# A change to a kernel

A Trainium2 kernel in raw Bass. Each change is traced through the code before it is run; then its result is given, and at the end why.

## The inputs

The reference program's inputs, by name, type and shape:

~~~text
x: float32 [8, 512, 256]
ctx_1024: float32 [8, 1024, 256]
mask_BxSxS2_bk0: bool [8, 512, 1024]
L0_xattn_w_q: float32 [256, 256]
L0_xattn_w_k: float32 [256, 256]
L0_xattn_w_v: float32 [256, 256]
L0_xattn_w_o: float32 [256, 256]
L0_ffn_w_router: float32 [256]
L0_ffn_W_qkv: float32 [768, 256]
L0_ffn_W_out: float32 [256, 256]
L0_ffn_g1: float32 [256]
L0_ffn_g2: float32 [256]
L0_ffn_W1: float32 [682, 256]
L0_ffn_W2: float32 [682, 256]
L0_ffn_W3: float32 [256, 682]
~~~

## The kernel

This version passes the check below. Parts that the changes do not touch are left out, as marked.

~~~python
from contextlib import ExitStack
import concourse.bass as bass
from concourse import mybir
P = 128
B = 8
S = 512
SK = 1024
D = 256
H = 16
HD = D // H
HV = HD + 1
KC = D // P
QT = S // P
KT = SK // P
WORDS = SK // 4
M2 = 2
H8 = H // M2
G = 4
HG = H // G
STEPS = G * KT
N_PAIR = 3
CAP = 128
DFF = 682
FT = 6
BIG = 2.0 ** 30
DEN_LOW, DEN_HIGH = 2.0 ** -60, 2.0 ** 60
LN_EPS = 1e-5
RMS_EPS = 1e-6
F32 = mybir.dt.float32
BF16 = mybir.dt.bfloat16
U8 = mybir.dt.uint8
I32 = mybir.dt.int32
ALU = mybir.AluOpType
ACT = mybir.ActivationFunctionType
AX = mybir.AxisListType
MISC = 7
BANK_FIRST = {"xT0": 0, "xT1": 1, "K00": 2, "K01": 4, "Q0": 5, "valid": MISC}
BANK_LAST = {"wo": 0, "rows": 0, "spread": 4, "rank0": 4, "rank1": 4, "rank2": 4, "rank3": 4, "gather": 0, "hidT": 7, "k,q": 0, "v": 7, "pv": 7, "wout": 0,
             "hid2T": 1, "flag": 6, "u0": 7, "w0": 0, "u1": 1, "w1": 2, "down": 3}
FS_STEP = 17
PE_SLOT = [("P", "K00:1", 0, False), ("F", "wo0", 1, False), ("F", "wo1", 2, False), ("P", "V0", 3, True),
# ... lines 42 to 45 left out
           ("F", "pv", 20, False), ("P", "V3", 21, False), ("F", "wout", 22, False), ("P", "K10", 23, False), ("F", "hid2T", 24, False),
           ("F", "u0", 25, False), ("F", "w0", 26, False), ("F", "u1", 27, False), ("F", "w1", 28, False),
           ("F", "down:0", 29, False), ("F", "down:1", 30, False), ("X", "K00:0", 31, False)]
ACT_SLOT = [("P", "K00", 0), ("P", "K11", 5), ("F", "spread", 6), ("P", "xT0", 7), ("P", "xT1", 8), ("F", "hidT", 14),
            ("F", "v", FS_STEP), ("F", "fs", FS_STEP), ("P", "K01", 19), ("P", "differ", 21), ("P", "K10", 23), ("F", "hid2T", 24),
            ("F", "u0", 25), ("F", "u1", 27)]
DVE_ORDER = [("A", "norm3"), ("F", "wo0"), ("F", "wo1"), ("P", "V0"), ("F", "y"), ("P", "stats"), ("P", "xn"), ("F", "order0"),
             ("F", "order1"), ("N", "norm0"), ("F", "order2"), ("F", "order3"), ("P", "Q0"), ("P", "V1"), ("F", "selected"), ("P", "Q1"),
             ("F", "base"), ("F", "q"), ("N", "norm1a"), ("F", "k"), ("N", "norm1b"), ("P", "V2"), ("F", "pv"), ("P", "V3"), ("F", "wout"),
             ("N", "norm2"), ("F", "u0"), ("F", "w0"), ("F", "u1"), ("F", "w1"), ("F", "down")]
PE_SLOT_0 = [("I", "V0", 0, False), ("I", "V1", 1, False), ("I", "K10", 2, False),
             ("I", "V2", 3, False), ("I", "K11", 4, False), ("I", "V3", 5, False), ("I", "Q1", 6, False), ("P", "K00:0", 8, False),
# ... lines 58 to 67 left out
POOL_ORDER = [("F", "var"), ("P", "var"), ("F", "scatter"), ("F", "rms0"), ("F", "causal"), ("F", "rms1"), ("P", "differ"), ("F", "add")]
PE_FFN = ["wo", "spread", "gather", "hidT", "k,q", "v", "fs", "pv", "wout", "hid2T", "flag", "u0", "u1", "w0",
          "w1", "down:0", "down:1"]
ACT_FFN = ["rows", "hidT", "v", "fs", "hid2T", "u0", "u1"]
DVE_FFN = ["wo", "score", "rank0", "rank1", "rank2", "rank3", "gather", "check all", "k,q", "last base", "pv", "wout", "check", "u0", "u1", "w0", "w1",
           "down"]
POOL_FFN = ["root", "rms0", "causal", "rms1", "add"]
SPARE = { "spread": 13, "gather": 14, "hidT": 10, "pv": 14, "wout": 6, "hid2T": 10}
SPARE_FIRST = 18
SPARE_Q0 = 2
PE_FFN_MAX = ["wo0", "wo1", "spread", "gather", "hidT", "kq", "v", "sc0", "sc1", "sc2", "sc3", "pT0", "pT1", "pT2", "pT3",
              "pv", "wout", "hid2T", "u0", "w0", "u1", "w1", "down"]
ACT_FFN_MAX = ["spread", "hidT", "v", "exp0", "exp1", "pT0", "pT1", "pT2", "pT3", "hid2T", "u0", "u1"]
DVE_FFN_MAX = ["wo0", "wo1", "y", "rank0", "rank1", "rank2", "rank3", "gather", "base", "kq", "sc0", "sc1", "soft0", "sc2", "sc3", "soft1",
               "pv", "wout", "u0", "w0", "u1", "w1", "down"]
POOL_FFN_MAX = ["var", "rms0", "rms1", "add"]
def program(nc, io, out):
    with ExitStack() as top:
        sb = lambda name, shape, dt=F32: top.enter_context(nc.sbuf_tensor(name, shape, dt))
        sem = lambda name: top.enter_context(nc.semaphore(name))
        pair_bank = [top.enter_context(nc.psum_tensor(f"pair_bank{i}", [P, 2, 512], F32)) for i in range(N_PAIR)]
        o_bank = top.enter_context(nc.psum_tensor("o_bank", [P, 512], F32))
        m_bank = top.enter_context(nc.psum_tensor("m_bank", [P, 512], F32))
        bank = [pair_bank[i // 2][:, i % 2] for i in range(2 * N_PAIR)] + [o_bank[:], m_bank[:]]
        ident = sb("ident", [P, P])
        ones_col = sb("ones_col", [P, 1])
        iota_r = sb("iota_r", [P, CAP])
        before = sb("before", [P, QT, S], BF16)
        block_of = sb("block_of", [P, H8])
        parity = sb("parity", [P, 2])
        causal = sb("causal", [P, CAP])
        neg_half = sb("neg_half", [P, QT])
        wq, wk, wv = (sb(n, [P, KC, D]) for n in ("wq_sb", "wk_sb", "wv_sb"))
        wo = sb("wo", [P, KC, D])
        wqkv = sb("wqkv", [P, KC, 3 * D])
        wout = sb("wout", [P, KC, D])
        w1, w2 = (sb(n, [P, KC, FT * P]) for n in ("w1", "w2"))
        w3 = sb("w3", [P, FT, D])
        wr_b, g1_b, g2_b = (sb(n, [P, D]) for n in ("wr_b", "g1_b", "g2_b"))
        valid = sb("valid", [P, B, KT])
        all_valid = sb("all_valid", [P, KT])
        ctx_in = sb("ctx_in", [P, KC, SK])
        x_in = sb("x_in", [P, QT, D])
        mask_in = sb("mask_in", [P, QT, SK], U8)
        mask_words = mask_in[:].rearrange("p t k -> p (t k)").bitcast(I32)
        k_sb = [sb(f"k_sb{i}", [P, M2, SK]) for i in range(2)]
        q_sb = [sb(f"q_sb{i}", [P, M2, 2, S]) for i in range(2)]
        va = [sb(f"va{i}", [P, KT, H * HV + 16]) for i in range(2)]
        probs = [sb(f"probs{i}", [P, HG, S]) for i in range(2)]
# ... lines 117 to 119 left out
        xn = sb("xn", [P, QT, D])
        xn_t = sb("xn_t", [P, KC, S])
        o_blk = sb("o_blk", [P, S])
        o_nrm = sb("o_nrm", [P, S])
        o_t = sb("o_t", [P, KC, S])
        inv_all = sb("inv_all", [P, B * G, S // 32])
        x1 = sb("x1", [P, QT, D])
# ... lines 127 to 141 left out
        in_order = nc.dram_tensor("in_order", [CAP, D + 1], F32, kind="Internal").ap()
# ... lines 143 to 145 left out
        hid = sb("hid", [P, D])
        hid_t = sb("hid_t", [P, KC, CAP])
        hid2_t = sb("hid2_t", [P, KC, CAP])
        k_f = sb("k_f", [P, M2, CAP])
        q_f = sb("q_f", [P, M2, 2, CAP])
        v_s = sb("v_s", [P, H * HV + 16])
        p_f = sb("p_f", [P, HG, M2, 2, CAP])
        p_head = lambda h: p_f[:, h % H8 // 2, h // H8, h % 2]
        inv_f = sb("inv_f", [P, B, S // 32])
        f_nrm = sb("f_nrm", [P, KC, QT, 32])
        os_t = sb("os_t", [P, KC, CAP])
        att = sb("att", [P, D])
        half_tanh = [sb(f"half_tanh{r}", [P, 3 * P]) for r in range(2)]
        silu2 = [sb(f"silu2{r}", [P, 3 * P]) for r in range(2)]
        gate = sb("gate", [P, FT, P])
        differs = sb("differs", [P, B])
        checks = sb("checks", [P, 3])
        flags = sb("flags", [1, 3])
        flags_i = sb("flags_i", [1, 1], I32)
        w_in = {n: sem(f"{n}_in") for n in ("wk", "wv", "wq", "ffn_w", "rows", "ctx_half")}
        before_set, spare_done = sem("before_set"), sem("spare_done")
        consts, w_zero, w_perm, valid_ready, valid_t = (
            sem("consts"), sem("w_zero"), sem("w_perm"), sem("valid_ready"), sem("valid_t"))
        ctx_ready, ctx_free, x_ready, x_free = sem("ctx_ready"), sem("ctx_free"), sem("x_ready"), sem("x_free")
        mask_ready, mask_free, differ_ready = sem("mask_ready"), sem("mask_free"), sem("differ_ready")
        var_ready, rstd_ready, xn_ready, xT_sb = sem("var_ready"), sem("rstd_ready"), sem("xn_ready"), sem("xT_sb")
        k_sb_ready, v_sb_ready, q_sb_ready = sem("k_sb_ready"), sem("v_sb_ready"), sem("q_sb_ready")
        bank_free = [sem(f"bank_free{i}") for i in range(8)]
        done = {n: sem(f"{n}_done") for n in (
            "K", "V", "xT", "Q", "wo", "spread", "gather", "hidT", "kq", "v", "sc", "pT", "pv", "wout", "hid2T", "u",
            "w", "down", "flag")}
# ... lines 177 to 187 left out
        tanh_ready, tanh_free, gate_ready, delta_ready = (
            sem("tanh_ready"), sem("tanh_free"), sem("gate_ready"), sem("delta_ready"))
        base_ready, base_stored, checks_ready = sem("base_ready"), sem("base_stored"), sem("checks_ready")
        by_head = lambda t: t[:, 0:H * HV].rearrange("p (h c) -> p h c", c=HV)
        def load_ctx(sp, b):
            sp.wait_ge(ctx_free, 2)
            sp.sem_inc(ctx_free, -2)
            sp.dma_start(ctx_in[:], io["ctxT"][b].rearrange("(c p) k -> p c k", p=P)).then_inc(ctx_ready, 16)
        def load_x(sp, b):
            sp.wait_ge(x_free, 1)
            sp.sem_inc(x_free, -1)
            sp.dma_start(x_in[:], io["x"][b].rearrange("(t p) d -> p t d", p=P)).then_inc(x_ready, 16)
        def load_residual(sp, b):
            sp.wait_ge(x1_free, 1)
            sp.sem_inc(x1_free, -1)
            sp.dma_start(x1[:], io["x"][b].rearrange("(t p) d -> p t d", p=P)).then_inc(xres_in, 16)
        def load_mask(sp, b):
            sp.wait_ge(mask_free, 1)
            sp.sem_inc(mask_free, -1)
            sp.dma_start(mask_in[:], io["mask"][b].rearrange("(t p) k -> p t k", p=P)).then_inc(mask_ready, 16)
        def store(sp, b):
            sp.wait_ge(base_ready, 1)
            sp.sem_inc(base_ready, -1)
            sp.dma_start(out[b].rearrange("(t p) d -> p t d", p=P), base[:]).then_inc(base_stored, 16)
        def load_selected(sp, n):
            sp.wait_ge(rows_placed, 16 * QT * (n + 1))
            sp.dma_start(x_tok[:], in_order[:]).then_inc(xtok_in, 16)
        def transposes(dst, srcs):
            for n, src in enumerate(srcs):
                last = nc.tensor.transpose(dst[:, n * P:(n + 1) * P], src, ident[:])
            return last
        strips = [slice(j, j + 32) for j in range(0, P, 32)]
        def product(dst, pairs, begins=True, ends=True):
            for n, (a, c) in enumerate(pairs):
                for j in strips:
                    last = nc.tensor.matmul(dst[j], a[:, j], c, start=(begins and n == 0),
                                            stop=(ends and n == len(pairs) - 1))
            return last
        def share(part, n):
            return range(n) if part is None else range(part * n // 2, (part + 1) * n // 2)
        def spare_products(n, dst):
            for k in range(n):
                last = nc.tensor.matmul(dst, before[:, 0, 0:P], before[:, 1], start=True, stop=True)
            return last
        def take_bank(pe, i):
            pe.wait_ge(bank_free[i], 1)
            pe.sem_inc(bank_free[i], -1)
            return bank[i]
        def pe_project(pe, stage, i, part=None):
# ... lines 237 to 271 left out
        def pe_ffn(pe, stage, i, part=None):
# ... lines 273 to 306 left out
            elif stage == "hidT":
                pe.wait_ge(hid_ready, 1)
                pe.sem_inc(hid_ready, -1)
                dst = take_bank(pe, i)
                transposes(dst, [hid[:, c * P:(c + 1) * P] for c in range(KC)]).then_inc(done["hidT"], 1)
            elif stage in ("q", "k"):
                if stage == "q":
# ... lines 314 to 330 left out
            elif stage == "kq":
# ... lines 332 to 334 left out
                for n, first in enumerate((D, D + P, 0, P)):
                    last = product(dst[:, n * CAP:(n + 1) * CAP],
                                   [(wqkv[:, c, first:first + P], hid_t[:, c]) for c in range(KC)])
                last.then_inc(done["kq"], 1)
            elif stage == "v":
                dst = take_bank(pe, i)
                product(dst[:, 0:D], [(hid_t[:, c], wqkv[:, c, 2 * D:3 * D]) for c in range(KC)]).then_inc(done["v"], 1)
            elif stage == "pv":
                pe.wait_ge(pf_causal, 1)
# ... lines 344 to 359 left out
            elif stage == "hid2T":
                pe.wait_ge(hid2_ready, 1)
                pe.sem_inc(hid2_ready, -1)
                dst = take_bank(pe, i)
                transposes(dst, [x_res[:, c * P:(c + 1) * P] for c in range(KC)]).then_inc(done["hid2T"], 1)
            elif stage in ("u0", "u1", "w0", "w1"):
                r = int(stage[1])
                if stage == "u0":
                    pe.wait_ge(hid2T_sb, 1)
                    pe.sem_inc(hid2T_sb, -1)
                w = w1 if stage[0] == "u" else w2
                dst = take_bank(pe, i)
                for f in range(3):
                    last = product(dst[:, f * P:(f + 1) * P],
                                   [(w[:, c, (3 * r + f) * P:(3 * r + f + 1) * P], hid2_t[:, c]) for c in range(KC)])
                last.then_inc(done[stage[0]], 1)
            elif stage == "down":
                pe.wait_ge(gate_ready, 2 if part is None else 1)
                pe.sem_inc(gate_ready, -2 if part is None else -1)
                dst = bank[i] if part == 1 else take_bank(pe, i)
                last = product(dst[:, 0:D], [(gate[:, f], w3[:, f]) for f in share(part, FT)], part != 1, part != 0)
                if part != 0:
                    last.then_inc(done["down"], 1)
            elif stage == "flag":
                pe.wait_ge(o_free, 1)
                pe.wait_ge(checks_ready, 1)
                pe.sem_inc(checks_ready, -1)
                nc.tensor.matmul(bank[i][0:1, 0:3], ones_col[:], checks[:], start=True, stop=True).then_inc(done["flag"], 1)
        def key_tile(b, s, r):
            m, t = s // KT // 2, s % KT
            return k_sb[b % 2][32 * r:32 * r + 32, m, t * P:(t + 1) * P]
        def query_tile(b, s, r):
            m, par = s // KT // 2, s // KT % 2
            return q_sb[b % 2][32 * r:32 * r + 32, m, par, :]
        def ring(b, s, e, after=0):
            n = STEPS * b + s + max(b - 1, 0) + (b > 0 and s > FS_STEP) + after
            return (2 * n + e) % N_PAIR
# ... lines 397 to 410 left out
        def pe_scores(pe, b, s):
            fresh = {0: 1, KT // 2: 1, 2 * KT: 2}.get(s, 0) if b == 0 else {0: 4}.get(s, 0)
            if fresh:
                pe.wait_ge(k_sb_ready, fresh)
# ... lines 415 to 444 left out
        def act_scores(act, b, s):
            for e in range(2):
                p = ring(b, s, e)
                act.wait_ge(s_ready[p], 1)
                act.sem_inc(s_ready[p], -1)
                nc.scalar.activation(probs[s % 2][:, 2 * e:2 * e + 2, :], pair_bank[p][:], ACT.Exp, scale=HD ** -0.5
                                     ).then_inc(s_free[p], 1)
# ... lines 452 to 472 left out
        def act_ffn(act, stage, i):
# ... lines 474 to 501 left out
            elif stage in ("u0", "u1"):
# ... lines 503 to 506 left out
                act.sem_inc(tanh_free, -1)
                nc.scalar.activation(half_tanh[r][:], bank[i][:, 0:3 * P], ACT.Tanh, scale=0.5).then_inc(tanh_ready, 1)
        def act_ffn_scores(act, b, s):
            for e in range(2):
                p = ring(b, s, e, 1)
                act.wait_ge(s_ready[p], 1)
                act.sem_inc(s_ready[p], -1)
                nc.scalar.activation(p_f[:, 2 * e:2 * e + 2].rearrange("p r m a k -> p r (m a k)"), pair_bank[p][:], ACT.Exp,
                                     scale=HD ** -0.5).then_inc(s_free[p], 1)
                act.drain().then_inc(pf_ready, 1)
# ... lines 517 to 534 left out
        def dve_project(dve, stage, b, i, ok, general=False):
# ... lines 536 to 571 left out
            elif stage[0] == "Q":
                m = int(stage[1])
                dve.wait_ge(done["Q"], 1)
                dve.sem_inc(done["Q"], -1)
                nc.vector.tensor_scalar(q_sb[b % 2][:, m, 0], bank[i], parity[:, 0:1], None, ALU.mult).then_inc(q_sb_ready, 1)
                nc.vector.tensor_scalar(q_sb[b % 2][:, m, 1], bank[i], parity[:, 1:2], None, ALU.mult).then_inc(bank_free[i], 1)
                dve.drain().then_inc(q_sb_ready, 1)
        def square_sum(dve, src, col):
            nc.vector.scalar_tensor_tensor(out=squares[:], in0=src, scalar=1.0, in1=src, op0=ALU.mult, op1=ALU.mult,
                                           accum_out=ms[:, col:col + 1])
            dve.drain().then_inc(ms_ready, 1)
        def select(t):
            return nc.vector.tensor_scalar(sel[:, t], iota_r[:], rank[:, t, 0:1], rank[:, t, 1:2], ALU.subtract, ALU.is_equal)
        def select_tile(t):
            select(t).then_inc(sel_ready, 1)
        def put(t):
            nc.vector.tensor_tensor(place[t][:], rank[:, t, 0:1], rank[:, t, 1:2], ALU.add).then_inc(place_ready, 1)
        def dve_ffn(dve, stage, b, i):
            if stage == "wo":
# ... lines 591 to 597 left out
                dve.drain()
                nc.vector.tensor_scalar(veps2[:], mv2[:, :, 1], LN_EPS, None, ALU.add).then_inc(var2_ready, 1)
                for t in range(QT):
                    last = nc.vector.tensor_scalar(y[:, t], bank[i + t][:, 0:D], mv2[:, t, 0:1], None, ALU.subtract)
# ... lines 602 to 612 left out
            elif stage in ("wo0", "wo1"):
# ... lines 614 to 619 left out
                nc.vector.tensor_tensor(x1[:, 2 * pr:2 * pr + 2], x1[:, 2 * pr:2 * pr + 2],
                                        bank[i].rearrange("p (t d) -> p t d", t=2), ALU.add).then_inc(bank_free[i], 1)
                dve.drain()
                for t in (2 * pr, 2 * pr + 1):
# ... lines 624 to 666 left out
            elif stage in ("gather", "selected"):
# ... lines 668 to 683 left out
                nc.vector.scalar_tensor_tensor(out=hid[:], in0=x_sel, scalar=ms[:, 0:1], in1=g1_b[:],
                                               op0=ALU.mult, op1=ALU.mult).then_inc(hid_ready, 1)
            elif stage in ("base", "last base"):
                if stage == "last base":
# ... lines 688 to 703 left out
            elif stage == "k,q":
# ... lines 705 to 709 left out
                for par in range(2):
                    last = nc.vector.tensor_scalar(q_f[:, :, par], bank[i + 1][:, 0:D].rearrange("p (m k) -> p m k", m=M2),
                                                   parity[:, par:par + 1], None, ALU.mult)
                last.then_inc(bank_free[i + 1], 1)
                dve.drain().then_inc(kq_sb, 1)
            elif stage == "kq":
# ... lines 716 to 718 left out
                for par in range(2):
                    last = nc.vector.tensor_scalar(q_f[:, :, par], bank[i][:, D:2 * D].rearrange("p (m k) -> p m k", m=M2),
                                                   parity[:, par:par + 1], None, ALU.mult)
                last.then_inc(bank_free[i], 1)
                dve.drain().then_inc(kq_sb, 1)
            elif stage == "pv":
# ... lines 725 to 732 left out
                for par in range(2):
                    nc.vector.tensor_tensor(f_nrm[:, :, :, par * HD:(par + 1) * HD], sums[:, :, par, :, 0:HD],
                                            inv[:, :, par].unsqueeze(3).broadcast_to([P, M2, QT, HD]), ALU.mult)
                dve.drain()
                nc.vector.transpose(os_t[:].rearrange("p m k -> p (m k)"), f_nrm[:].rearrange("p m c r -> p (m c r)")
                                    ).then_inc(os_ready, 1)
            elif stage == "wout":
                dve.wait_ge(done["wout"], 1)
                dve.sem_inc(done["wout"], -1)
                nc.vector.tensor_tensor(x_res[:], x_sel, bank[i][:, 0:D], ALU.add)
                dve.drain()
                square_sum(dve, x_res[:], 2)
                nc.vector.tensor_copy(att[:], bank[i][:, 0:D]).then_inc(bank_free[i], 1)
                dve.wait_ge(rms_ready, 1)
                dve.sem_inc(rms_ready, -1)
                nc.vector.scalar_tensor_tensor(out=x_res[:], in0=x_res[:], scalar=ms[:, 2:3], in1=g2_b[:],
                                               op0=ALU.mult, op1=ALU.mult).then_inc(hid2_ready, 1)
            elif stage in ("u0", "u1"):
                r = int(stage[1])
                dve.wait_ge(tanh_ready, 1)
                dve.sem_inc(tanh_ready, -1)
                nc.vector.scalar_tensor_tensor(out=silu2[r][:], in0=half_tanh[r][:], scalar=1.0, in1=bank[i][:, 0:3 * P],
                                               op0=ALU.add, op1=ALU.mult).then_inc(bank_free[i], 1)
                dve.drain().then_inc(tanh_free, 1)
            elif stage in ("w0", "w1"):
                r = int(stage[1])
                dve.wait_ge(done["w"], 1)
                dve.sem_inc(done["w"], -1)
                nc.vector.scalar_tensor_tensor(out=gate[:, 3 * r:3 * r + 3].rearrange("p f k -> p (f k)"), in0=bank[i][:, 0:3 * P],
                                               scalar=0.5, in1=silu2[r][:], op0=ALU.mult, op1=ALU.mult
                                               ).then_inc(bank_free[i], 1)
                dve.drain().then_inc(gate_ready, 1)
            elif stage == "check all":
                nc.vector.tensor_scalar(ties[0][:], inv_all[:].rearrange("p n c -> p (n c)"), DEN_LOW, None, ALU.is_ge)
                dve.drain()
                nc.vector.scalar_tensor_tensor(out=ties[0][:], in0=inv_all[:].rearrange("p n c -> p (n c)"), scalar=DEN_HIGH,
                                               in1=ties[0][:], op0=ALU.is_le, op1=ALU.mult, accum_out=checks[:, 0:1])
                dve.wait_ge(mask_free, 1)
                nc.vector.tensor_reduce(checks[:, 1:2], differs[:], op=ALU.add, axis=AX.X)
            elif stage == "check":
                nc.vector.tensor_scalar(ties[0][:, 0:B * S // 32], inv_f[:].rearrange("p b c -> p (b c)"), DEN_LOW, None,
                                        ALU.is_ge)
                dve.drain()
                nc.vector.scalar_tensor_tensor(out=ties[0][:, 0:B * S // 32], in0=inv_f[:].rearrange("p b c -> p (b c)"),
                                               scalar=DEN_HIGH, in1=ties[0][:, 0:B * S // 32], op0=ALU.is_le, op1=ALU.mult,
                                               accum_out=checks[:, 2:3])
                dve.drain().then_inc(checks_ready, 1)
            elif stage == "down":
                dve.wait_ge(done["down"], 1)
                dve.sem_inc(done["down"], -1)
                nc.vector.tensor_tensor(att[:], att[:], bank[i][:, 0:D], ALU.add).then_inc(bank_free[i], 1)
                dve.drain().then_inc(delta_ready, 1)
        def pool_project(pool, stage):
            if stage == "var":
                pool.wait_ge(var_ready, 1)
                pool.sem_inc(var_ready, -1)
                nc.gpsimd.tensor_scalar(veps[:], mv[:, :, 1], LN_EPS, None, ALU.add)
                pool.drain()
                nc.gpsimd.tensor_tensor(rstd[:], veps[:], neg_half[:], ALU.pow).then_inc(rstd_ready, 1)
            elif stage == "differ":
                pool.wait_ge(mask_ready, 32)
                pool.sem_inc(mask_ready, -32)
                first = mask_row[:].bitcast(I32)
                for t in range(QT):
                    last = nc.gpsimd.tensor_tensor(mask_words[:, t * WORDS:(t + 1) * WORDS], mask_words[:, t * WORDS:(t + 1) * WORDS],
                                                   first, ALU.subtract)
                last.then_inc(differ_ready, 1)
        def pool_ffn(pool, stage, n=None):
# ... lines 801 to 824 left out
            elif stage == "add":
# ... lines 826 to 829 left out
                nc.gpsimd.indirect_dma_start(out.rearrange("b s d -> (b s) d"), bass.IndirectOffsetOnAxis(row_of[:, 0:1], 0),
                                             att[:], None, compute_op=ALU.add).then_inc(added, 16)
                if n != B - 1:
                    pool.wait_ge(added, 16 * (n + 1))
# ... lines 834 to 842 left out
        def slots(b, table):
            has = {"A": b > 0, "F": b > 0, "N": True, "P": b < B - 1, "X": b < B - 2, "I": True}
            return [e[1:] + (e[0],) for e in table if has[e[0]]]
        with ExitStack() as ctx:
            own = lambda name, shape, dt=F32: ctx.enter_context(nc.sbuf_tensor(name, shape, dt))
# ... lines 848 to 853 left out
            def _(sp):
                def load_mask_and_row(b):
                    load_mask(sp, b)
                    sp.dma_start(mask_row[:], io["mask"][b, 0].partition_broadcast(P)).then_inc(mask_ready, 16)
                load_x(sp, 0)
                for w, n, s in ((w_perm_in[0], "wkT", "wk"), (w_perm_in[1], "wqT", "wq")):
                    sp.dma_start(w, io[n].rearrange("(c p) n -> p c n", p=P)).then_inc(w_in[s], 16)
                sp.wait_ge(ctx_free, 2)
                sp.sem_inc(ctx_free, -2)
                for e, ready in enumerate((ctx_ready, w_in["ctx_half"])):
                    keys = slice(e * 512, (e + 1) * 512)
                    sp.dma_start(ctx_in[:, :, keys], io["ctxT"][0].rearrange("(c p) k -> p c k", p=P)[:, :, keys]
                                 ).then_inc(ready, 16)
                sp.dma_start(wv[:], io["wvT"].rearrange("(c p) n -> p c n", p=P)).then_inc(w_in["wv"], 16)
                for b in range(B):
                    sp.dma_start(rows_u8[b * KT:(b + 1) * KT], io["mask"][b, 0].rearrange("(t p) -> t p", p=P)
                                 ).then_inc(w_in["rows"], 16)
                load_residual(sp, 0)
                load_x(sp, 1)
                load_mask_and_row(0)
                load_ctx(sp, 1)
                sp.wait_ge(w_zero, 1)
                sp.sem_inc(w_zero, -1)
                sp.dma_start(wo[:], io["woT"].rearrange("(c p) n -> p c n", p=P)).then_inc(w_in["ffn_w"], 16)
                sp.dma_start(wqkv[:], io["wqkvT"].rearrange("(c p) n -> p c n", p=P)).then_inc(w_in["ffn_w"], 16)
                sp.dma_start(wout[:], io["woutT"].rearrange("(c p) n -> p c n", p=P)).then_inc(w_in["ffn_w"], 16)
                sp.dma_start(w1[:, :, 0:DFF], io["w1T"].rearrange("(c p) n -> p c n", p=P)).then_inc(w_in["ffn_w"], 16)
                sp.dma_start(w2[:, :, 0:DFF], io["w2T"].rearrange("(c p) n -> p c n", p=P)).then_inc(w_in["ffn_w"], 16)
                full = DFF // P
                sp.dma_start(w3[:, 0:full], io["w3T"][0:full * P].rearrange("(c p) n -> p c n", p=P)
                             ).then_inc(w_in["ffn_w"], 16)
                sp.dma_start(w3[0:DFF - full * P, full], io["w3T"][full * P:DFF]).then_inc(w_in["ffn_w"], 16)
                for dst, name in ((wr_b, "w_router"), (g1_b, "g1"), (g2_b, "g2")):
                    sp.dma_start(dst[:], io[name].partition_broadcast(P)).then_inc(w_in["ffn_w"], 16)
                for b in range(B):
                    if b + 2 < B:
                        load_x(sp, b + 2)
                    if b > 0:
                        load_selected(sp, b - 1)
                        load_residual(sp, b)
                        store(sp, b - 1)
                    if b + 1 < B:
                        load_mask_and_row(b + 1)
                    if b + 2 < B:
                        load_ctx(sp, b + 2)
                store(sp, B - 1)
            N_FFN_W = 10
            @block.gpsimd
            def _(pool):
                nc.gpsimd.memset(before[:], 1.0).then_inc(before_set, 1)
                nc.gpsimd.memset(ident[:], 0.0)
                nc.gpsimd.memset(neg_half[:], -0.5)
                nc.gpsimd.memset(causal[:], 0.0)
                nc.gpsimd.memset(block_of[:], 1.0)
                nc.gpsimd.memset(ones_col[:], 1.0)
                nc.gpsimd.memset(all_valid[:], 1.0)
                nc.gpsimd.memset(va[0][:, :, H * HV:], 1.0)
                pool.drain()
                nc.gpsimd.affine_select(out=ident[:], in_=ident[:], compare_op=ALU.not_equal, fill=1.0, base=0,
                                        pattern=[[-1, P]], channel_multiplier=1)
                nc.gpsimd.affine_select(out=block_of[:], in_=block_of[:], compare_op=ALU.is_ge, fill=0.0,
                                        base=0, pattern=[[-HD, H8]], channel_multiplier=1)
                pool.drain()
                nc.gpsimd.affine_select(out=block_of[:], in_=block_of[:], compare_op=ALU.is_gt, fill=0.0,
                                        base=HD, pattern=[[HD, H8]], channel_multiplier=-1)
                pool.drain().then_inc(consts, 1)
                pool_project(pool, "var")
                nc.gpsimd.memset(w1[:, :, DFF:], 0.0)
                nc.gpsimd.memset(w2[:, :, DFF:], 0.0)
                nc.gpsimd.memset(w3[:, DFF // P], 0.0)
                pool.drain().then_inc(w_zero, 1)
                nc.gpsimd.memset(va[1][:, :, H * HV:], 1.0)
                nc.gpsimd.memset(v_s[:], 1.0)
                nc.gpsimd.iota(y_tok[:, :, D], pattern=[[P, QT]], base=0, channel_multiplier=1,
                               allow_small_or_imprecise_dtypes=True)
                nc.gpsimd.iota(iota_r[:], pattern=[[1, CAP]], base=0, channel_multiplier=0,
                               allow_small_or_imprecise_dtypes=True)
                pool.wait_ge(spare_done, 1)
                for t in range(QT):
                    nc.gpsimd.affine_select(out=before[:, t], in_=before[:, t], compare_op=ALU.is_gt, fill=0.0,
                                            base=t * P, pattern=[[-1, S]], channel_multiplier=1)
                nc.gpsimd.affine_select(out=causal[:], in_=causal[:], compare_op=ALU.is_ge, fill=-1e30,
                                        base=0, pattern=[[-1, CAP]], channel_multiplier=1)
                pool.drain().then_inc(consts, 1)
                pool_project(pool, "differ")
                for b in range(B):
                    for stage, kind in slots(b, POOL_ORDER):
                        if kind == "F":
                            pool_ffn(pool, stage, b - 1)
                        else:
                            pool_project(pool, stage)
                for stage in POOL_FFN:
                    pool_ffn(pool, stage, B - 1)
            @block.scalar
            def _(act):
                for n, (w, s) in enumerate(((wk, "wk"), (wq, "wq"))):
                    act.wait_ge(w_in[s], 16)
                    for c in range(KC):
                        nc.scalar.activation(w[:, c].rearrange("p (m h d) -> p m h d", m=M2, h=H8),
                                             w_perm_in[n][:, c].rearrange("p (m d h) -> p m h d", m=M2, h=H8), ACT.Copy)
                    act.drain().then_inc(w_perm, 1)
                for stage in ("K00", "xT0", "xT1", "K01"):
                    act_project(act, stage, 0, BANK_FIRST[stage])
                for b in range(B):
                    todo = slots(b, ACT_SLOT if b > 0 else ACT_SLOT_0)
                    for s in range(STEPS):
                        act_scores(act, b, s)
                        for stage, at, kind in todo:
                            if at == s and kind in ("P", "I", "X"):
                                act_project(act, stage, b if stage == "differ" else b + {"I": 0, "P": 1, "X": 2}[kind], MISC)
                            elif at == s and stage == "fs":
                                act_ffn_scores(act, b, s)
                            elif at == s:
                                act_ffn(act, stage, MISC)
                act_project(act, "differ", B - 1, MISC)
                for stage in ACT_FFN:
                    if stage == "fs":
                        act_ffn_scores(act, B - 1, STEPS - 1)
                    else:
                        act_ffn(act, stage, BANK_LAST[stage])
            @block.vector
            def _(dve):
                for s in bank_free:
                    dve.sem_inc(s, 1)
                for s in s_free:
                    dve.sem_inc(s, 1)
                for s in (x_free, mask_free, o_free, x1_free):
                    dve.sem_inc(s, 1)
                dve.sem_inc(ctx_free, 2)
                dve.sem_inc(tanh_free, 2)
                dve.sem_inc(add_done, 1)
                nc.vector.memset(first_row[:], 0.0)
                dve_project(dve, "stats", 0, MISC, None)
                dve.wait_ge(consts, 1)
                nc.vector.tensor_reduce(parity[:], block_of[:].rearrange("p (h a) -> p a h", a=2), op=ALU.add, axis=AX.X)
                dve_project(dve, "xn", 0, MISC, None)
                dve.wait_ge(w_in["rows"], 16 * B)
                nc.vector.tensor_scalar(rows[:], rows_u8[:], -1.0, 1.0, ALU.mult, ALU.add).then_inc(valid_ready, 1)
                dve.wait_ge(valid_t, 1)
                nc.vector.tensor_copy(valid[:].rearrange("p b t -> p (b t)"), bank[BANK_FIRST["valid"]][:, 0:B * KT]
                                      ).then_inc(bank_free[BANK_FIRST["valid"]], 1)
                dve_project(dve, "Q0", 0, BANK_FIRST["Q0"], None)
                dve.drain()
                for b in range(B):
                    if b == 1:
                        dve.wait_ge(consts, 2)
                        dve.wait_ge(w_in["ffn_w"], 16 * N_FFN_W)
                    for stage, kind in slots(b, DVE_ORDER if b > 0 else DVE_ORDER_0):
                        dve.drain()
                        if kind == "A":
                            dve_norm(dve, b - 1, int(stage[4]))
                        elif kind == "N":
                            dve_norm(dve, b, int(stage[4]), stage[5:])
                        elif kind in ("P", "I"):
                            dve_project(dve, stage, b + (kind == "P"), MISC, valid[:, b + (kind == "P")])
                        else:
                            dve_ffn(dve, stage, b - 1, MISC)
                dve.drain()
                dve_norm(dve, B - 1, G - 1)
                dve.drain()
                for stage in DVE_FFN:
                    dve_ffn(dve, stage, B - 1, BANK_LAST.get(stage, MISC))
                    dve.drain()
                dve.wait_ge(done["flag"], 1)
                dve.sem_inc(done["flag"], -1)
                nc.vector.tensor_scalar(flags[0:1, 0:1], bank[BANK_LAST["flag"]][0:1, 0:1], float(P * B * G * S // 32), None,
                                        ALU.not_equal)
                nc.vector.tensor_scalar(flags[0:1, 1:2], bank[BANK_LAST["flag"]][0:1, 1:2], 0.0, None, ALU.is_gt)
                nc.vector.tensor_scalar(flags[0:1, 2:3], bank[BANK_LAST["flag"]][0:1, 2:3], float(P * B * S // 32), None,
                                        ALU.not_equal)
                dve.drain()
                nc.vector.tensor_reduce(flags_i[:], flags[:], op=ALU.max, axis=AX.X)
                dve.drain()
            @block.tensor
            def _(pe):
                def stage_part(name):
                    return name.split(":")[0], MISC, int(name.split(":")[1]) if ":" in name else None
                def valid_keys():
                    pe.wait_ge(valid_ready, 1)
                    pe.sem_inc(valid_ready, -1)
                    dst = take_bank(pe, BANK_FIRST["valid"])
                    nc.tensor.transpose(dst[:, 0:B * KT], rows[:], ident[0:B * KT, 0:B * KT]).then_inc(valid_t, 1)
# ... lines 1036 to 1041 left out
                pe_project(pe, "xT1", BANK_FIRST["xT1"])
                pe.wait_ge(w_in["ctx_half"], 16)
                pe_project(pe, "K01", BANK_FIRST["K01"], 0)
                valid_keys()
# ... lines 1046 to 1048 left out
                spare_products(SPARE_Q0, o_bank[:]).then_inc(spare_done, 1)
                pe.wait_ge(w_in["wv"], 16)
                for i in range(4):
                    pe.wait_ge(bank_free[i], 1)
                for b in range(B):
                    todo = slots(b, PE_SLOT if b > 0 else PE_SLOT_0)
                    if b == 1:
                        pe.wait_ge(w_in["ffn_w"], 16 * N_FFN_W)
                    for s in range(STEPS):
                        if b == 0 and s == 1:
# ... lines 1059 to 1090 left out
        with ExitStack() as ctx:
            own = lambda name, shape, dt=F32: ctx.enter_context(nc.sbuf_tensor(name, shape, dt))
# ... lines 1093 to 1099 left out
            gsem = lambda name: top.enter_context(nc.semaphore(name))
# ... lines 1101 to 1170 left out
            def _(sp):
                general = sp.value_load(flags_i[0:1, 0:1], min_val=0, max_val=1)
                sp.wait_ge(added, 16 * B)
                with sp.If(general == 1):
                    with sp.Fori(0, B) as b:
                        load_x(sp, b)
                        load_ctx(sp, b)
                        load_mask(sp, b)
                        load_residual(sp, b)
                        store(sp, b)
                    sp.wait_ge(added, 32 * B)
            @block.gpsimd
            def _(pool):
                general = pool.value_load(flags_i[0:1, 0:1], min_val=0, max_val=1)
                with pool.If(general == 1):
                    pool.wait_ge(added, 16 * B)
                    pool.sem_inc(add_done, 1)
                    for b in range(B):
                        pool_project(pool, "var")
                        for stage in POOL_FFN_MAX:
                            pool_ffn(pool, stage, B + b)
            @block.scalar
            def _(act):
                general = act.value_load(flags_i[0:1, 0:1], min_val=0, max_val=1)
                with act.If(general == 1):
                    with act.Fori(0, B) as b:
                        for stage in ("K00", "K01", "K10", "K11", "xT0", "xT1"):
                            act_project(act, stage, 0, MISC)
                        for s in range(STEPS):
                            for e in range(2):
                                act.wait_ge(g_ready[e], 1)
                                act.sem_inc(g_ready[e], -1)
                                nc.scalar.activation(probs[s % 2][:, 2 * e:2 * e + 2, :], pair_bank[e][:], ACT.Exp,
                                                     scale=HD ** -0.5).then_inc(g_read[e], 1)
                        for stage in ACT_FFN_MAX:
                            if stage[0:2] in ("ex", "pT"):
                                act_ffn_max(act, stage, MISC)
                            else:
                                act_ffn(act, stage, MISC)
            @block.vector
            def _(dve):
                general = dve.value_load(flags_i[0:1, 0:1], min_val=0, max_val=1)
                with dve.If(general == 1):
                    nc.vector.tensor_scalar(lower[:], ident[:], -BIG, None, ALU.mult)
                    nc.vector.memset(neg_rows, 0.0)
                    nc.vector.memset(first_row[:], 0.0)
                    dve.drain().then_inc(lower_set, 1)
                    for i in range(2):
                        dve.sem_inc(g_read[i], 1)
                        dve.sem_inc(m_read[i], 1)
                    with dve.Fori(0, B) as b:
                        dve_project(dve, "stats", 0, MISC, None)
                        dve.wait_ge(mask_ready, 16)
                        dve.sem_inc(mask_ready, -16)
                        nc.vector.tensor_copy(mask_bf, mask_in[:])
                        dve.drain().then_inc(mask_free, 1)
                        nc.vector.tensor_reduce(masked[:], mask_bf, op=ALU.add, axis=AX.X)
                        dve.drain()
                        nc.vector.tensor_scalar(has_key[:], masked[:], float(SK), None, ALU.is_lt)
                        dve.drain()
                        for t in range(QT):
                            nc.vector.tensor_scalar(mask_fix[:, t], mask_bf[:, t], has_key[:, t:t + 1], None, ALU.mult)
                        dve.drain().then_inc(fix_ready, 1)
                        dve_project(dve, "xn", 0, MISC, None, general=True)
                        for stage in ("V0", "V1", "V2", "V3", "Q0", "Q1"):
                            dve_project(dve, stage, 0, MISC, all_valid[:])
                        for n in range(H):
                            for t in range(QT):
                                i = t % 2
                                dve.wait_ge(m_ready[i], 1)
                                dve.sem_inc(m_ready[i], -1)
                                nc.vector.tensor_reduce(neg_max[:, t, n:n + 1], pair_bank[i][:], op=ALU.max, axis=AX.XY,
                                                        negate=True).then_inc(m_read[i], 1)
                        dve.drain().then_inc(neg_ready, 1)
                        dve.wait_ge(negT_ready, 1)
                        dve.sem_inc(negT_ready, -1)
                        nc.vector.tensor_copy(neg_rows[0:H, :], bank[MISC][0:H, :]).then_inc(bank_free[MISC], 1)
                        dve.drain().then_inc(neg_rows_set, 1)
                        for g in range(G):
                            dve.drain()
                            dve_norm(dve, 0, g)
                        for stage in DVE_FFN_MAX:
                            dve.drain()
                            if stage[0:2] in ("kq", "sc", "so"):
                                dve_ffn_max(dve, stage, MISC)
                            else:
                                dve_ffn(dve, stage, 0, MISC)
                        dve.drain()
# ... lines 1259 to 1326 left out
def kernel(**inputs):
# ... lines 1328 to 1333 left out
    def head_minor(w):
        return c(w.reshape(M2, H8, HD, D).transpose(0, 2, 1, 3).reshape(D, D).T)
# ... lines 1336 to 1353 left out
    io = {n: nc.dram_tensor(f"in_{n}", v.shape, mybir.dt.from_np(v.dtype), kind="ExternalInput").ap()
          for n, v in arrays.items()}
    out = nc.dram_tensor("out_dram", (B, S, D), mybir.dt.float32, kind="ExternalOutput").ap()
# ... lines 1357 to 1360 left out
~~~

## The check

Each version is built for the chip and then run in the instruction-level simulator with its race detector on. The run must end, and the outputs must be finite and agree with the reference within bounds. A version can fail by a data race, a semaphore race, a deadlock, NaN or inf, wrong values, a read of memory that it has not written, or a refusal by the build. The simulator fills memory that was never written with NaN and refuses most reads of bytes that still belong to an earlier tile.

## Change 1, to the kernel above

~~~diff
--- before.py
+++ after.py
@@ -22,6 +22,8 @@
 CAP = 128
 DFF = 682
 FT = 6
+REST = DFF - (FT - 1) * P
+W2_REST = 64
 BIG = 2.0 ** 30
 DEN_LOW, DEN_HIGH = 2.0 ** -60, 2.0 ** 60
 LN_EPS = 1e-5
@@ -101,7 +103,7 @@
         wo = sb("wo", [P, KC, D])
         wqkv = sb("wqkv", [P, KC, 3 * D])
         wout = sb("wout", [P, KC, D])
-        w1, w2 = (sb(n, [P, KC, FT * P]) for n in ("w1", "w2"))
+        w1, w2 = sb("w1", [P, KC, FT * P]), sb("w2", [P, KC, (FT - 1) * P])
         w3 = sb("w3", [P, FT, D])
         wr_b, g1_b, g2_b = (sb(n, [P, D]) for n in ("wr_b", "g1_b", "g2_b"))
         valid = sb("valid", [P, B, KT])
@@ -157,6 +159,7 @@
         att = sb("att", [P, D])
         half_tanh = [sb(f"half_tanh{r}", [P, 3 * P]) for r in range(2)]
         silu2 = [sb(f"silu2{r}", [P, 3 * P]) for r in range(2)]
+        w_rest = sb("w_rest", [REST, P])
         gate = sb("gate", [P, FT, P])
         differs = sb("differs", [P, B])
         checks = sb("checks", [P, 3])
@@ -369,10 +372,10 @@
                     pe.sem_inc(hid2T_sb, -1)
                 w = w1 if stage[0] == "u" else w2
                 dst = take_bank(pe, i)
-                for f in range(3):
+                for f in range(2 if stage == "w1" else 3):
                     last = product(dst[:, f * P:(f + 1) * P],
                                    [(w[:, c, (3 * r + f) * P:(3 * r + f + 1) * P], hid2_t[:, c]) for c in range(KC)])
-                last.then_inc(done[stage[0]], 1)
+                last.then_inc(done[stage[0]], 2 if stage == "u1" else 1)
             elif stage == "down":
                 pe.wait_ge(gate_ready, 2 if part is None else 1)
                 pe.sem_inc(gate_ready, -2 if part is None else -1)
@@ -749,6 +752,10 @@
                                                op0=ALU.mult, op1=ALU.mult).then_inc(hid2_ready, 1)
             elif stage in ("u0", "u1"):
                 r = int(stage[1])
+                if r == 1:
+                    dve.wait_ge(done["u"], 1)
+                    dve.sem_inc(done["u"], -1)
+                    nc.vector.tensor_scalar(w_rest[:], bank[i][W2_REST:W2_REST + REST, 2 * P:3 * P], 0.5, None, ALU.mult)
                 dve.wait_ge(tanh_ready, 1)
                 dve.sem_inc(tanh_ready, -1)
                 nc.vector.scalar_tensor_tensor(out=silu2[r][:], in0=half_tanh[r][:], scalar=1.0, in1=bank[i][:, 0:3 * P],
@@ -756,10 +763,14 @@
                 dve.drain().then_inc(tanh_free, 1)
             elif stage in ("w0", "w1"):
                 r = int(stage[1])
+                if r == 1:
+                    nc.vector.tensor_tensor(gate[0:REST, FT - 1], w_rest[:], silu2[r][0:REST, 2 * P:3 * P], ALU.mult)
                 dve.wait_ge(done["w"], 1)
                 dve.sem_inc(done["w"], -1)
-                nc.vector.scalar_tensor_tensor(out=gate[:, 3 * r:3 * r + 3].rearrange("p f k -> p (f k)"), in0=bank[i][:, 0:3 * P],
-                                               scalar=0.5, in1=silu2[r][:], op0=ALU.mult, op1=ALU.mult
+                n = 3 - r
+                nc.vector.scalar_tensor_tensor(out=gate[:, 3 * r:3 * r + n].rearrange("p f k -> p (f k)"),
+                                               in0=bank[i][:, 0:n * P], scalar=0.5, in1=silu2[r][:, 0:n * P],
+                                               op0=ALU.mult, op1=ALU.mult
                                                ).then_inc(bank_free[i], 1)
                 dve.drain().then_inc(gate_ready, 1)
             elif stage == "check all":
@@ -878,7 +889,10 @@
                 sp.dma_start(wqkv[:], io["wqkvT"].rearrange("(c p) n -> p c n", p=P)).then_inc(w_in["ffn_w"], 16)
                 sp.dma_start(wout[:], io["woutT"].rearrange("(c p) n -> p c n", p=P)).then_inc(w_in["ffn_w"], 16)
                 sp.dma_start(w1[:, :, 0:DFF], io["w1T"].rearrange("(c p) n -> p c n", p=P)).then_inc(w_in["ffn_w"], 16)
-                sp.dma_start(w2[:, :, 0:DFF], io["w2T"].rearrange("(c p) n -> p c n", p=P)).then_inc(w_in["ffn_w"], 16)
+                w2_in = io["w2T"].rearrange("(c p) n -> p c n", p=P)
+                whole = (FT - 1) * P
+                sp.dma_start(w2[:], w2_in[:, :, 0:whole]).then_inc(w_in["ffn_w"], 16)
+                sp.dma_start(w1[:, :, whole + W2_REST:whole + W2_REST + REST], w2_in[:, :, whole:DFF]).then_inc(w_in["ffn_w"], 16)
                 full = DFF // P
                 sp.dma_start(w3[:, 0:full], io["w3T"][0:full * P].rearrange("(c p) n -> p c n", p=P)
                              ).then_inc(w_in["ffn_w"], 16)
@@ -897,7 +911,7 @@
                     if b + 2 < B:
                         load_ctx(sp, b + 2)
                 store(sp, B - 1)
-            N_FFN_W = 10
+            N_FFN_W = 11
             @block.gpsimd
             def _(pool):
                 nc.gpsimd.memset(before[:], 1.0).then_inc(before_set, 1)
@@ -919,7 +933,7 @@
                 pool.drain().then_inc(consts, 1)
                 pool_project(pool, "var")
                 nc.gpsimd.memset(w1[:, :, DFF:], 0.0)
-                nc.gpsimd.memset(w2[:, :, DFF:], 0.0)
+                nc.gpsimd.memset(gate[:, FT - 1], 0.0)
                 nc.gpsimd.memset(w3[:, DFF // P], 0.0)
                 pool.drain().then_inc(w_zero, 1)
                 nc.gpsimd.memset(va[1][:, :, H * HV:], 1.0)
~~~

### Trace

1. Hunks in diff order.
- Constants: `REST` = 682 − 640 = 42, `W2_REST` = 64.
- `w2` shrinks to [128, 2, 640].
- New `w_rest` [42, 128].
- `pe_ffn`: `w1` makes two products instead of three. The last product of `u1` raises `done["u"]` by 2.
- `dve_ffn` u1: a wait and decrement on `done["u"]`, then a read of `bank[i][64:106, 256:384]` into `w_rest`.
- `dve_ffn` w1: a new product into `gate[0:42, 5]`; the fused product covers n = 3 − r blocks.
- SP: the `w2` load is split, its rest landing in `w1[:, :, 704:746]`; `N_FFN_W` becomes 11.
- Pool: the memset of the `w2` tail becomes a memset of `gate[:, 5]`.

2. Space. `w2` loses 2·128·4 = 1024 bytes per partition and `w_rest` adds 512. The total falls by 512 bytes.

3. Weight layout. Does the second load overlap the first in `w1`? The first fills columns 0..681 and the second 704..745. The memset covers 682..767, followed by `pool.drain().then_inc(w_zero, 1)`, and SP waits on `w_zero` before either load. Block 5 is therefore u in 640..681, zero in 682..703, w2 in 704..745, zero to 767. All of it is written.

4. DMA count. The loads are wo, wqkv, wout, w1, w2, w2 rest, two for w3, and three broadcasts: 11. PE and DVE both wait for 176, so the new constant agrees.

5. Arithmetic. For `u1`, r = 1, f = 2 takes columns 640..767. Output partitions 0..41 hold u and 64..105 hold the w2 product. `w_rest` is half of the latter. `silu2[1][0:42, 256:384]` is (tanh(u/2)+1)·u, so the product equals what the old line formed. For r = 1, n = 2, `gate[:, 3:5]` receives blocks 3 and 4, which are the two that PE computes. `w2` block 4 ends at 640, within its new width. Values agree.

6. Rows 42..127 of `gate[:, 5]`. Who writes them before `down` reads? `nc.gpsimd.memset(gate[:, FT - 1], 0.0)`, ordered through `w_zero`, SP's loads and the `ffn_w` waits. DVE later rewrites only rows 0..41, so the zeros stay. Spurious silu values in partitions 64..105 are finite and are not copied into gate.

7. Operands. `tensor_scalar` has one PSUM input, starting at partition 64, and an SBUF output starting at 0. The new `tensor_tensor` has two SBUF inputs that both start at partition 0, so the quadrant hazard does not arise. The write into `w_rest` is separated from its read by the drain that ends `u1`. Is the new gate write ahead of `done["w"]` safe against the previous `down` reads? DVE's preceding `down` waited for `done["down"]`, so it is.

8. Values of `done["u"]`. `u0` adds 1 and ACT takes it; the two ACT lines sit among lines 503 to 506, left out, though the old protocol with +1 implies one ACT consumer. `u1` adds 2, for ACT and for DVE.
First trip, b = 1, `MISC`: u0 gives 1, ACT brings it to 0, DVE u0 passes `tanh_ready`, bank 7 is freed, and after w0 PE u1 gives 2. ACT and DVE each subtract 1: 0.
Middle batches repeat this.
Last trip: u0 uses bank 7 and u1 uses bank 1, so the value may reach 3 before ACT's first decrement. DVE reaches u1 only after `tanh_ready` from ACT u0, so it then sees 2 or 0. Numerically no wait is starved, and no deadlock appears.

9. Ordering on that semaphore. After +2, ACT's u1 wait and DVE's `dve.wait_ge(done["u"], 1)` both test for at least 1. DVE's next line, `dve.sem_inc(done["u"], -1)`, runs before its `tanh_ready` wait. Does anything order this decrement with ACT's wait? ACT u1 signals DVE only through `tanh_ready`, waited for after the decrement. DVE signals ACT through `tanh_free`, raised at the end of the stage; it starts at 2, so it does not gate the first use. The decrement can therefore land before or after ACT's wait, and ACT's decrement before or after DVE's wait. Both outcomes have safe counts, but a subtraction by one engine is unordered with another engine's wait on the same semaphore. In the printed lines the semaphores that are decremented have one consuming engine each; `ffn_w` and `consts`, which several engines wait on, are never lowered.

10. The bank itself. Formerly DVE touched the u1 bank only after `tanh_ready`, hence after the Tanh. Now `nc.vector.tensor_scalar(w_rest[:], bank[i][W2_REST:...]...)` reads partitions 64..105 once `done["u"]` is up, exactly when ACT's Tanh reads all 128 partitions of the same bank. The Trainium skill's PSUM page states that ScalarE read with VectorE read on one bank and quadrant collides, reads against reads included. Both are reads, so a detector of conflicting bytes alone would not see it; as a bank conflict it is a second, real fault. Bank release closes: `bank_free` is raised by the later silu instruction on the same in-order engine.

11. The +2 on a matmul. The Trainium skill's overview gives compute semaphores an increment of 1. Whether the builder refuses 2 is not shown in the printed lines, so this remains a smaller risk.

12. Weighing. Data, sizes and counts close. Two unordered points remain, both in `u1` and both present in every batch: the shared, twice-decremented `done["u"]` and the concurrent PSUM reads. The semaphore conflict is met first, since the decrement precedes the read. The safe numeric counts leave some chance of passing. The forecast is a semaphore race on `done["u"]`, with the bank conflict next in rank.

Verdict before the run: it fails with a semaphore race (chance of passing: 34 in 100).

### Result

The version failed with a data race.

~~~text
PsumBankConflict: PSUM bank conflict (core 0): Activation READ(m_bank) and the earlier DVE READ(m_bank) both use PSUM bank 7, partitions 64-95, and nothing orders them: the earlier instruction is DVE instruction #174 and engine Activation is only synchronized with DVE instructions through #173.
Prior Instruction I-3177 : DVE TensorScalarPtr out=[dt.float32@w_rest_set:[[128, 42], [1, 128]]] in=[dt.float32@m_bank_set+33024:[[512, 42], [1, 128]], 0.5] op0=AluOpType.mult reverse0=False op1=AluOpType.bypass reverse1=False apply_transpose=False is_tensor_scalar_addr=False is_scalar_tensor_tensor=False is_tensor_tensor_scan=False negate_second_output=False 
Current Instruction I-1204 : ACT Activation out=[dt.float32@half_tanh1_set:[[384, 128], [1, 384]]] in=[dt.float32@m_bank_set:[[512, 128], [1, 384]], 0, 0.5, 0] func=ActivationFunctionType.Tanh  update:S[tanh_ready]++1
~~~

## Trying a fix

Step 10 found it: I-3177, DVE #174, is the `w_rest` read; I-1204 is ACT's Tanh, ordered only after #173; both use bank 7, partitions 64-95. The read belongs after the `tanh_ready` wait, which removes step 9's second consumer of `done["u"]` too.

~~~diff
--- before.py
+++ after.py
@@ -376,5 +376,5 @@
                     last = product(dst[:, f * P:(f + 1) * P],
                                    [(w[:, c, (3 * r + f) * P:(3 * r + f + 1) * P], hid2_t[:, c]) for c in range(KC)])
-                last.then_inc(done[stage[0]], 2 if stage == "u1" else 1)
+                last.then_inc(done[stage[0]], 1)
             elif stage == "down":
                 pe.wait_ge(gate_ready, 2 if part is None else 1)
@@ -753,10 +753,8 @@
             elif stage in ("u0", "u1"):
                 r = int(stage[1])
-                if r == 1:
-                    dve.wait_ge(done["u"], 1)
-                    dve.sem_inc(done["u"], -1)
-                    nc.vector.tensor_scalar(w_rest[:], bank[i][W2_REST:W2_REST + REST, 2 * P:3 * P], 0.5, None, ALU.mult)
                 dve.wait_ge(tanh_ready, 1)
                 dve.sem_inc(tanh_ready, -1)
+                if r == 1:
+                    nc.vector.tensor_scalar(w_rest[:], bank[i][W2_REST:W2_REST + REST, 2 * P:3 * P], 0.5, None, ALU.mult)
                 nc.vector.scalar_tensor_tensor(out=silu2[r][:], in0=half_tanh[r][:], scalar=1.0, in1=bank[i][:, 0:3 * P],
                                                op0=ALU.add, op1=ALU.mult).then_inc(bank_free[i], 1)
~~~

The Tanh raises `tanh_ready` on completion, so both DVE reads of the bank now follow it, and the later silu read still raises `bank_free`. `done["u"]` goes back to one increment per stage, likely for ACT alone. The folded product, `w_rest` and the 11 loads stay. A fault hidden behind the first message, in the tail of `gate` or the values, remains possible, but the trace's sizes and arithmetic close, so a pass is expected. Chance of passing: 91 in 100.

The patched version passed the check.

The run confirms that the bank conflict is gone and that counts and values hold; the patched version was not run on a chip. The patch cures the fault: `tanh_ready` now orders both reads of the bank. It gives up the early `w_rest` read, begun before the Tanh was done. Holding the Tanh until that read would also serve, but needs a further signal. That ACT alone takes `done["u"]` rests on left-out lines.

## Why change 1 failed

The deciding rule is on the Trainium skill's PSUM page: one engine at a time per bank and quadrant, reads against reads included. Before the change, DVE's only read of that bank in stage `u1` stood after `tanh_ready`, which the Tanh itself raises. A chip would be harmed whenever the reads overlap: the skill measures `PSUM_COLLISION` for this pairing, and mostly wrong data for the readers. On the chip: not run.

The trace in hindsight. Step 10 had the fault, with the right lines and rule, but step 12 ranked it second: "The semaphore conflict is met first, since the decrement precedes the read." Step 9 was wrong to count that as a race. DVE's decrement follows its own wait on `done["u"]`, so it is ordered after the increment of 2 that ACT's `u1` wait, likely among the left-out lines, also counts. A decrement so ordered is safe, although nothing orders it against the other wait, when the count that it leaves, here 2 − 1 = 1, still meets that wait. The same goes for ACT's decrement against DVE's wait, if ACT waits before it in the left-out lines. That left the bank read as the one real fault.

Step 8 also miscounts: on the last trip DVE may see 1 as well as 2, when ACT has already taken its share for `u1`. Step 9's general remark is false as well: `mask_ready` is lowered by Pool in `pool.sem_inc(mask_ready, -32)` and, on the general path, by DVE in `dve.sem_inc(mask_ready, -16)`, and `mask_free`, which SP lowers, is also waited on by DVE in `check all`. Step 11's worry closes too, since the build accepted the increment of 2 and the run went on.

To carry over. When a change lets a second engine access a PSUM bank, check that something orders it against the other engine's access to the same bank and quadrant, even if both only read.
